# A change to a kernel

A Trainium2 kernel in raw Bass. Each change is traced through the code before it is run; then its result is given, and at the end why.

## The inputs

From the reference program:

~~~python
kernel_name = 'mk_prb_d1_jaxref_r8_2d1c0c'
~~~

The reference program's inputs, by name, type and shape:

~~~text
L0_attn_x: float32 [32, 256, 128]
L0_attn_wq: float32 [16, 128, 8]
L0_attn_bq: float32 [16, 1, 8]
L0_attn_wk: float32 [16, 128, 8]
L0_attn_bk: float32 [16, 1, 8]
L0_attn_wv: float32 [16, 128, 8]
L0_attn_bv: float32 [16, 1, 8]
L0_attn_wo: float32 [128, 128]
L0_attn_bo: float32 [128]
L0_ffn_W_r: float32 [128, 128]
L0_ffn_W_k: float32 [128, 128]
L0_ffn_W_v: float32 [128, 128]
L0_ffn_mu_r: float32 [128]
L0_ffn_mu_k: float32 [128]
~~~

## The kernel

This version passes the check below. Parts that the changes do not touch are left out, as marked.

~~~python
from contextlib import ExitStack
import concourse.bass as bass
from concourse import mybir
F32 = mybir.dt.float32
BF16 = mybir.dt.bfloat16
ALU = mybir.AluOpType
ACT = mybir.ActivationFunctionType
AX_X = mybir.AxisListType.X
P = 128
B, S, D = 32, 256, 128
H = 16
E = D // H
ST = S // P
SCALE = float(E) ** -0.5
EPS = 1e-5
G = 4
NG = H // G
SW = 32
VW = SW // 2
MW = VW + E + 1
# ... lines 21 to 23 left out
KS = TERMS * E
RG = P // 2
KE = KS + 3
Q_SLOTS = {"h": (0, 3, 1), "m": (3, 6, 2), "l": (4, 5, 1)}
K_SLOTS = {"h": (2, 5, 1), "m": (0, 6, 5), "l": (1, 2, 1)}
SPILLS = 5
HALF = H // 2
# ... lines 31 to 37 stand in the diff
WARM = 9
MAX_BANK = (0, 1, 2, 0, 1, 2, 0, 1, 0, 2, 1, 0, 2, 1, 0, 2)
def before_in_bank(v):
    return next(i for i in (*range(v - 1, -1, -1), *range(H - 1, v, -1)) if MAX_BANK[i] == MAX_BANK[v])
def rows_of(u):
    return u // HALF, (u % HALF) // 2, u % 2
def split_attention_ffn_kernel(nc, x, weights, columns, bo, out):
# ... lines 45 to 47 left out
    with ExitStack() as ctx:
        def sb(name, shape, dt=F32):
            return ctx.enter_context(nc.sbuf_tensor(name, shape, dt))
        def psum(name, shape, dt=F32):
            return ctx.enter_context(nc.psum_tensor(name, shape, dt))
        def sem(name):
            return ctx.enter_context(nc.semaphore(name))
        w = sb("w", [P, 7, D])
        col = sb("col", [P, 5])
        bo_all = sb("bo_all", [P, D])
        ident = sb("ident", [P, P])
        ident16 = sb("ident16", [P, P], BF16)
        x_in = [sb(f"x_in{i}", [P, ST, D]) for i in range(TURN)]
# ... lines 61 to 67 left out
        xn = sb("xn", [P, ST, D])
        xn_t = [sb(f"xn_t{i}", [P, 1 + S]) for i in range(TURN)]
        qk_h = sb("qk_h", [P, 2, S], BF16)
        qk_rest = sb("qk_rest", [P, 2, S])
        qk_m = sb("qk_m", [P, 2, S], BF16)
        qk_l = sb("qk_l", [P, 2, S], BF16)
# ... lines 74 to 76 left out
        zeros = sb("zeros", [P, ST, 2, PR])
        max_parts = [sb(f"max_parts{i}", [P, ST, 2, 3, PR], BF16) for i in range(2)]
        shift = [sb(f"shift{i}", [2 * 3 * PR, S], BF16) for i in range(2)]
# ... lines 80 to 87 stand in the diff
        gate = sb("gate", [P, ST * D])
        act_r = sb("act_r", [P, S])
        act_sq = sb("act_sq", [P, S])
        ffn = sb("ffn", [P, ST * D])
        x_bo = [sb(f"x_bo{i}", [P, ST, D]) for i in range(TURN)]
        rest = [sb(f"rest{i}", [P, ST * D]) for i in range(2)]
        projected = sb("projected", [P, ST * D])
        y = [sb(f"y{i}", [P, ST * D]) for i in range(2)]
# ... lines 96 to 102 stand in the diff
        ident_zero, ident_made, consts_made = sem("ident_zero"), sem("ident_made"), sem("consts_made")
        k_filled = [sem(f"k_filled{i}") for i in range(2)]
        val_made = sem("val_made")
        x_in_done = [sem(f"x_in_done{i}") for i in range(TURN)]
# ... lines 107 to 113 stand in the diff
        m_done, l_done = sem("m_done"), sem("l_done")
        spill_done = sem("spill_done")
        ops_in = [sem(f"ops_in{i}") for i in range(2)]
        max_scores = [sem(f"max_scores{u}") for u in range(H)]
        max_done = [sem(f"max_done{u}") for u in range(H)]
        max_h = [sem(f"max_h{i}") for i in range(2)]
        max_rest1 = [sem(f"max_rest1_{i}") for i in range(2)]
        max_m = [sem(f"max_m{i}") for i in range(2)]
        max_split = [sem(f"max_split{i}") for i in range(2)]
        shift_psum = [sem(f"shift_psum{i}") for i in range(2)]
        shift_done = [sem(f"shift_done{i}") for i in range(2)]
        shift_in = [sem(f"shift_in{i}") for i in range(2)]
        exp_scores = [sem(f"exp_scores{u}") for u in range(H)]
# ... lines 127 to 135 stand in the diff
                                                         sem("gate_done"))
        act_sq_done, ffn_psum, ffn_done = sem("act_sq_done"), sem("ffn_psum"), sem("ffn_done")
        x_bo_done, rest_done, y_done = sem("x_bo_done"), sem("rest_done"), sem("y_done")
        out_done = [sem(f"out_done{i}") for i in range(2)]
        N_WEIGHT_DMAS = 3
        def after(eng, semaphore, count):
            if not isinstance(count, int) or count > 0:
                eng.wait_ge(semaphore, count)
        def steps(eng, step, transfers=()):
            def straight(t):
                def n(d):
                    return min(t + d + 1, B)
                step(t, t % TURN, n, lambda d, m: 16 * m * n(d), lambda d: 16 * min((t + d) // 2 + 1, B // 2),
                     lambda d: 16 * min((t + d) // TURN + 1, B // TURN), lambda d: 0 <= t + d < B)
            for t in range(T_FIRST, TURN * LOOP[0]):
                straight(t)
            with eng.Fori(*LOOP) as k:
                done = {j: eng.compute_val(k * TURN + (j + 1)) for j in range(-3, TURN + 5)}
                transferred = {(j, m): eng.compute_val(k * (16 * m * TURN) + 16 * m * (j + 1))
                               for m in transfers for j in range(-1, TURN + 2)}
                pair = {j: eng.compute_val(k * (8 * TURN) + 16 * (j + 1)) for j in range(-2, TURN // 2 + 2)}
                quad = {j: eng.compute_val(k * 16 + 16 * (j + 1)) for j in range(0, 3)}
                for c in range(TURN):
                    step(k * TURN + c, c, lambda d, c=c: done[c + d], lambda d, m, c=c: transferred[c + d, m],
                         lambda d, c=c: pair[(c + d) // 2], lambda d, c=c: quad[(c + d) // TURN], lambda d: True)
            for t in range(TURN * LOOP[1], T_LAST + 1):
                straight(t)
        x_dram = x.rearrange("b (n p) d -> b p n d", p=P)
        out_dram = out.rearrange("b (n p) d -> b p n d", p=P)
        block = ctx.enter_context(nc.Block())
        @block.sync
        def _(sp):
            def load_x(b, parity):
                return sp.dma_start(x_in[parity][:, :, :], x_dram[b]).then_inc(x_in_done[parity], 16)
            load_x(0, 0)
            sp.dma_start(w[:, :, :], weights).then_inc(weights_in, 16)
            sp.dma_start(col[:, :], columns).then_inc(weights_in, 16)
            sp.dma_start(bo_all[:, :], bo.partition_broadcast(P)).then_inc(weights_in, 16)
            for b in range(1, TURN):
                load_x(b, b)
            def load_ops(half, p, spilled, before):
                after(sp, spill_done, spilled)
                after(sp, ops_in[half], before)
                for r in range(2):
                    src = spill[p].rearrange("a s (e g pr) c -> g (s e) a (pr c)", e=E, pr=PR)[2 * half + r]
                    sp.dma_start(ops[p][RG * r:RG * r + KS, half], src).then_inc(ops_in[half], 16)
            def load_shift(half, p, count, before):
                after(sp, shift_done[half], count)
                after(sp, shift_in[half], before)
                for r in range(2):
                    sp.dma_start(ops[p][RG * r + KS:RG * r + KE, half, 0],
                                 shift[half][3 * PR * r:3 * PR * (r + 1), :]).then_inc(shift_in[half], 16)
            def spill_l(p, n):
                slots = (Q_SLOTS["l"][0], TERMS + K_SLOTS["l"][0])
                sp.wait_ge(l_done, n(2))
                dst = spill[p].rearrange("a s p c -> (a s) p c")[slots[0]:slots[1] + 1:slots[1] - slots[0]]
                sp.dma_start(dst.rearrange("a p c -> p a c"), qk_l[:, :, :]).then_inc(spill_done, 16)
            def spill_part(p, part, tile, made, n):
                for a, slots in ((1, K_SLOTS[part]), (0, Q_SLOTS[part])):
                    sp.wait_ge(made[a], n(2))
                    dst = spill[p, a, slots[0]:slots[1]:slots[2]].rearrange("s p c -> p s c")
                    src = tile[:, a, :].unsqueeze(1).broadcast_to([P, len(range(*slots)), S])
                    sp.dma_start(dst, src).then_inc(spill_done, 16)
            def step(t, c, n, moved, paired, quad, live):
                p = c % 2
                if live(4) and live(0):
                    sp.wait_ge(x_bo_done, n(0))
                    sp.wait_ge(xn_done, n(0))
                    load_x(t + 4, c)
                if live(1):
                    after(sp, exp_scores[H - 1], n(-1))
                    load_ops(1, 1 - p, moved(1, SPILLS), moved(0, 2))
                if live(2):
                    after(sp, ops_in[0], moved(0, 2))
                    after(sp, ops_in[1], moved(0, 2))
                    after(sp, spill_done, moved(1, SPILLS))
                    spill_part(p, "h", qk_h, h_done, n)
                if live(0):
                    load_shift(1, p, n(0), moved(-1, 2))
                if live(2):
                    spill_part(p, "m", qk_m, (m_done, m_done), n)
                    spill_l(p, n)
                    after(sp, exp_scores[HALF - 1], n(0))
                    if not live(0):
                        sp.wait_ge(k_filled[p], 1)
# ... lines 221 to 230 stand in the diff
        @block.gpsimd
        def _(pool):
            nc.gpsimd.memset(ident[:, :], 0.0).then_inc(ident_zero, 1)
            pool.wait_ge(ident_zero, 1)
            nc.gpsimd.affine_select(out=ident[:, :], in_=ident[:, :], compare_op=ALU.not_equal, fill=1.0, base=0,
                                    pattern=[[-1, P]], channel_multiplier=1).then_inc(ident_made, 1)
            nc.gpsimd.memset(ops[1][:, :, 1, :, :], 1.0).then_inc(k_filled[1], 1)
            pool.wait_ge(consts_made, 1)
            def split_max(half, count, before):
                m, zero = neg_max[half], zeros[:, :, :, :]
                part = [max_parts[half][:, :, :, j, :] for j in range(3)]
                last_unit = HALF * (half + 1) - 1
                after(pool, max_done[last_unit], count)
                after(pool, shift_psum[half], before)
                nc.gpsimd.tensor_tensor(part[0], m[:, :, :, :], zero, ALU.add).then_inc(max_h[half], 1)
                pool.wait_ge(max_h[half], count)
                nc.gpsimd.tensor_tensor(max_rest[half][:, :, :, :], m[:, :, :, :], part[0],
                                        ALU.subtract).then_inc(max_rest1[half], 1)
                pool.wait_ge(max_rest1[half], count)
                nc.gpsimd.tensor_tensor(part[1], max_rest[half][:, :, :, :], zero, ALU.add).then_inc(max_m[half], 1)
                pool.wait_ge(max_m[half], count)
                nc.gpsimd.tensor_tensor(part[2], max_rest[half][:, :, :, :], part[1],
                                        ALU.subtract).then_inc(max_split[half], 1)
            def step(t, c, n, moved, paired, quad, live):
# ... lines 255 to 261 stand in the diff
                    after(pool, rest_done, n(-2))
                    nc.gpsimd.tensor_tensor(x_bo[(c + 2) % TURN][:, :, :], x_in[(c + 2) % TURN][:, :, :],
                                            bo_all[:, :].unsqueeze(1).broadcast_to([P, ST, D]),
                                            ALU.add).then_inc(x_bo_done, 1)
                if live(3) and live(2):
                    for i in range(ST):
                        last = nc.gpsimd.tensor_scalar(xn[:, i, :], x_in[(c + 3) % TURN][:, i, :], moments[:, i, 0:1],
                                                       rstd[:, i:i + 1], ALU.subtract, ALU.mult)
                    last.then_inc(xn_done, 1)
                if live(2):
# ... lines 272 to 281 stand in the diff
                    nc.gpsimd.tensor_tensor(qk_l[:, :, :], qk_rest[:, :, :], qk_m[:, :, :],
                                            ALU.subtract).then_inc(l_done, 1)
                if live(-1):
                    pool.wait_ge(ffn_done, n(-1))
                    after(pool, y_done, n(-3))
                    pool.wait_ge(x_bo_done, n(-1))
                    nc.gpsimd.tensor_tensor(rest[1 - p][:, :], ffn[:, :],
                                            x_bo[(c - 1) % TURN][:, :, :].rearrange("p n d -> p (n d)"),
                                            ALU.add).then_inc(rest_done, 1)
                if live(1):
                    split_max(0, n(1), n(0))
                if live(2):
                    src = xn_t[(c + 2) % TURN]
                    prev, cur = src[:, 0:S], src[:, 1:1 + S]
                    mix = mixed_x[p]
                    pool.wait_ge(xn_t_done, n(2))
                    after(pool, mu_dx_done, n(1))
                    nc.gpsimd.tensor_tensor(dx[:, :], cur, prev, ALU.subtract).then_inc(dx_done, 1)
                    pool.wait_ge(dx_done, n(2))
                    after(pool, gate_psum, n(0))
                    nc.gpsimd.tensor_tensor(mix[:, :, :], dx[:, :].unsqueeze(1).broadcast_to([P, 2, S]),
                                            col[:, C_MUR:C_MUK + 1].unsqueeze(2).broadcast_to([P, 2, S]),
                                            ALU.mult).then_inc(mu_dx_done, 1)
# ... lines 305 to 322 stand in the diff
        @block.scalar
        def _(act):
            act.wait_ge(consts_made, 1)
            nc.scalar.activation(scratch[:, :], minus_half[:, :], ACT.Exp).then_inc(tables_in, 1)
            act.wait_ge(weights_in, 16 * N_WEIGHT_DMAS)
            def move_shift(half, bank, count, before):
# ... lines 329 to 334 stand in the diff
                if a == 1:
                    after(act, spill_done, moved(1, SPILLS))
                nc.scalar.activation(qk_h[:, a, :], bank[:, 0:S], ACT.Identity,
# ... lines 338 to 344 stand in the diff
                for u in range(H):
                    if live(0):
                        g = u // G
# ... lines 348 to 350 left out
                        nc.scalar.activation(probs[g % 2][:, u % G, :, :], bank_exp[u % 2][:, :, :], ACT.Exp,
                                             scale=SCALE).then_inc(exp_done[u], 1)
                    if u == 1 and live(0):
                        move_shift(1, near, n(0), moved(-1, 2))
                    if u == 1 and live(-1):
                        act.wait_ge(mix_psum[NG - 1], n(-1))
                        nc.scalar.copy(mixed[:, :, :], bank_val[:, :, :]).then_inc(mixed_done, 1)
# ... lines 358 to 375 stand in the diff
                            act.wait_ge(val_made, 1)
# ... lines 377 to 389 stand in the diff
            for i in range(TURN):
                nc.vector.memset(xn_t[i][:, 0:1], 0.0)
            nc.vector.memset(zeros[:, :, :, :], 0.0)
            nc.vector.memset(eps[:, :], EPS)
            nc.vector.memset(minus_half[:, :], -0.5).then_inc(consts_made, 1)
            nc.vector.memset(bank_val[:, :, :], 0.0)
            nc.vector.memset(ops[0][:, :, 1, :, :], 1.0).then_inc(k_filled[0], 1)
            def fill_constants():
                nc.vector.tensor_scalar(w[:, W_VV, :], w[:, W_VV, :], 0.5, None, ALU.mult)
                nc.vector.tensor_copy(ident16[:, :], ident[:, :]).then_inc(consts_made, 1)
                for i in range(2):
                    blocks = val[i][:, :, :, :, :].rearrange("p n k b w -> p (n k) b w")
                    nc.vector.memset(blocks[:, :, :, 0:E], 0.0)
                    nc.vector.memset(blocks[:, :, :, E + 1:VW], 0.0)
                    nc.vector.memset(blocks[:, :, 1, E:E + 1], 0.0)
                    last = nc.vector.memset(blocks[:, :, 0:3:2, E:E + 1], 1.0)
                last.then_inc(val_made, 1)
            def take_high(a, bank, count, before):
                dve.wait_ge(h_done[a], count)
                after(dve, l_done, before)
                nc.vector.scalar_tensor_tensor(out=qk_rest[:, a, :], in0=bank[:, 0:S],
                                               scalar=col[:, C_BQ + a:C_BQ + a + 1], in1=qk_h[:, a, :],
                                               op0=ALU.add, op1=ALU.subtract).then_inc(qk_rest_done[a], 1)
            def normalise_first():
                dve.wait_ge(rstd_done, 1)
                for i in range(ST):
                    last = nc.vector.tensor_scalar(xn[:, i, :], x_in[0][:, i, :], moments[:, i, 0:1],
                                                   rstd[:, i:i + 1], ALU.subtract, ALU.mult)
                last.then_inc(xn_done, 1)
            def split_first():
                dve.wait_ge(qk_rest_done[0], 1)
                dve.wait_ge(qk_rest_done[1], 1)
                nc.vector.tensor_copy(qk_m[:, :, :], qk_rest[:, :, :]).then_inc(m_done, 1)
                dve.wait_ge(m_done, 1)
# ... lines 424 to 431 stand in the diff
                        dve.wait_ge(stats_done, n(4))
                        after(dve, xn_done, n(3))
                    if live(ahead):
                        hf, pr, r = rows_of(v ^ 1)
                        dve.wait_ge(max_scores[v], n(ahead))
                        if v % HALF == 0:
                            after(dve, max_split[hf], n(ahead - 1))
                        nc.vector.tensor_reduce(out=neg_max[hf][:, :, r, pr], in_=bank_max[MAX_BANK[v]][:, :, :], axis=AX_X,
                                                op=ALU.max, negate=True).then_inc(max_done[v], 1)
                    if u == 1 and live(2):
                        take_high(0, far, n(2), n(1))
# ... lines 443 to 469 stand in the diff
                        last.then_inc(moments_done, 1)
                        if not live(3):
                            normalise_first()
# ... lines 473 to 476 left out
                    if u == 15 and live(3):
                        take_high(1, far, n(3), n(2))
            steps(dve, step, (SPILLS,))
        @block.tensor
# ... lines 481 to 487 stand in the diff
                    pe.wait_ge(val_done, count)
                    after(pe, mixed_done, before)
                fresh = g % 2 == 0
                for i in range(ST):
                    for j in range(G):
                        weights = val[parity][:, i, G * (g // 2) + j].rearrange("p b w -> p (b w)")
                        last = nc.tensor.matmul(bank_val[SW * j:SW * j + MW, g // 2, :],
                                                weights[:, 0:MW] if fresh else weights[:, VW:VW + MW],
                                                probs[g % 2][:, j, i, :], start=(fresh and i == 0),
                                                stop=(not fresh and i == ST - 1))
                last.then_inc(mix_psum[g], 1)
            def transpose_shift(half, bank):
                for st in range(ST):
                    last = nc.tensor.transpose(shift_in_bank(bank)[:, st * P:(st + 1) * P],
                                               max_parts[half][:, st].rearrange("p r j k -> p (r j k)"),
                                               ident16[:, :])
# ... lines 504 to 524 stand in the diff
                    max_hf, max_pr, _ = rows_of(v)
                    if live(0):
# ... lines 527 to 533 stand in the diff
                            pe.wait_ge(ops_in[max_hf], moved(ahead, 2))
                        last_in_bank = before_in_bank(v)
                        after(pe, max_done[last_in_bank], n(ahead) if last_in_bank < v else n(ahead - 1))
                    for i in range(ST):
                        if live(0):
                            rows = slice(RG * r, RG * r + KE)
                            exp_mm = nc.tensor.matmul(bank_exp[r][:, i, :], ops[p][rows, hf, 1, pr, i * P:(i + 1) * P],
                                                      ops[p][rows, hf, 0, pr, :], start=True, stop=True)
                        if live(ahead) and not live(0):
                            rows, of = slice(RG * r, RG * r + KS), ops[(p + ahead) % 2]
                            nc.tensor.matmul(bank_exp[r][:, i, :], of[rows, max_hf, 0, max_pr, i * P:(i + 1) * P],
                                             of[rows, max_hf, 1, max_pr, :], start=True, stop=True)
                        if live(ahead):
                            rows, of = slice(RG * (1 - r), RG * (1 - r) + KS), ops[(p + ahead) % 2]
                            max_mm = nc.tensor.matmul(bank_max[MAX_BANK[v]][:, i, :],
                                                      of[rows, max_hf, 0, max_pr, i * P:(i + 1) * P],
                                                      of[rows, max_hf, 1, max_pr, :], start=True, stop=True)
                    if live(0):
# ... lines 552 to 614 stand in the diff
                                                    start=True, stop=True)
                        last.then_inc(val_psum, 1)
# ... lines 617 to 630 stand in the diff
                        project(c, n, live)
            steps(pe, step, (2,))
def kernel(L0_attn_x, L0_attn_wq, L0_attn_bq, L0_attn_wk, L0_attn_bk, L0_attn_wv, L0_attn_bv, L0_attn_wo, L0_attn_bo,
           L0_ffn_W_r, L0_ffn_W_k, L0_ffn_W_v, L0_ffn_mu_r, L0_ffn_mu_k):
    import numpy as np
    import concourse.bacc as bacc
    from concourse.bass_utils import run_bass_kernel_spmd
    def by_rows(a):
# ... lines 639 to 652 stand in the diff
    args = [nc.dram_tensor(name, a.shape, mybir.dt.from_np(a.dtype), kind="ExternalInput").ap()
            for name, a in arrays.items()]
    args.append(nc.dram_tensor("y_out", (B, S, D), F32, kind="ExternalOutput").ap())
# ... lines 656 to 658 left out
~~~

## The check

Each version is built for the chip and then run in the instruction-level simulator with its race detector on. The run must end, and the outputs must be finite and agree with the reference within bounds. A version can fail by a data race, a semaphore race, a deadlock, NaN or inf, wrong values, a read of memory that it has not written, or a refusal by the build. The simulator fills memory that was never written with NaN and refuses most reads of bytes that still belong to an earlier tile. The race detector takes semaphore waits and drains, with what follows from them, as order. Queue order serves between TensorE's matmuls and transposes, except in the row-tile case below; on another engine it does not order a compute instruction's write after an earlier compute instruction's read, whatever the distance. It also counts as data races, when nothing orders them, two engines on one PSUM bank and 32-partition quadrant, reads included; two matmuls from different row tiles of one tiling mode into one bank and quadrant; and two Pool instructions in which different Q7 cores both read or both write the same 16 partitions, the cores being counted from each operand's start partition. A wait on an engine's compute instruction covers its earlier compute instructions. Most reads of SBUF or PSUM bytes last written under another tensor's name are refused, padding included.

## Change 1, to the kernel above

~~~diff
--- before.py
+++ after.py
@@ -31,7 +31,7 @@
 PR = HALF // 2
 W_Q, W_K, W_V, W_O, W_R, W_KK, W_VV = range(7)
 C_BQ, C_BK, C_BV, C_MUR, C_MUK = range(5)
-T_FIRST, T_LAST = -4, B
+T_FIRST, T_LAST = -4, B + 1
 TURN = 4
 LOOP = (1, 7)
 LEAD = 2
@@ -80,8 +80,8 @@
         probs = [sb(f"probs{i}", [P, G, ST, S]) for i in range(2)]
         val = [sb(f"val{i}", [P, ST, H // 2, 3, VW]) for i in range(2)]
         mixed = sb("mixed", [P, 2, S])
-        inv_den = sb("inv_den", [P, ST * H])
-        att = sb("att", [P, ST * H, E])
+        inv_den = sb("inv_den", [P, 2, H])
+        att = sb("att", [P, H, 2, E])
         att_t = sb("att_t", [P, S])
         dx = sb("dx", [P, S])
         mixed_x = [sb(f"mixed_x{i}", [P, 2, S]) for i in range(2)]
@@ -96,7 +96,7 @@
         bank_max = [psum(f"bank_max{i}", [P, ST, S]) for i in range(3)]
         bank_exp = [psum(f"bank_exp{i}", [P, ST, S]) for i in range(2)]
         bank_val = psum("bank_val", [P, 2, S])
-        misc = [psum(f"misc{i}", [P, 2 * S]) for i in range(2)]
+        misc = psum("misc", [P, 2, 2 * S])
         def shift_in_bank(bank):
             return bank[0:2 * 3 * PR, 0:S // 2].bitcast(BF16)
         weights_in = sem("weights_in")
@@ -107,7 +107,8 @@
         stats_done, moments_done, var_done, rstd_done = (sem("stats_done"), sem("moments_done"), sem("var_done"),
                                                          sem("rstd_done"))
         tables_in = sem("tables_in")
-        xn_done, xn_t_psum, xn_t_done = sem("xn_done"), sem("xn_t_psum"), sem("xn_t_done")
+        xn_done, xn_t_done = sem("xn_done"), sem("xn_t_done")
+        xn_t_psum = [sem(f"xn_t_psum{r}") for r in range(2)]
         qk_psum = [sem(f"{a}_psum") for a in "qk"]
         h_done = [sem(f"{a}_h_done") for a in "qk"]
         qk_rest_done = [sem(f"{a}_rest_done") for a in "qk"]
@@ -127,9 +128,10 @@
         exp_done = [sem(f"exp_done{u}") for u in range(H)]
         val_psum, val_done = sem("val_psum"), sem("val_done")
         mix_psum = [sem(f"mix_psum{g}") for g in range(NG)]
-        mixed_done, tokens_psum = sem("mixed_done"), sem("tokens_psum")
+        mixed_done, tokens_psum = sem("mixed_done"), [sem(f"tokens_psum{r}") for r in range(2)]
         inv_done, att_done = sem("inv_done"), sem("att_done")
-        att_t_psum, att_t_done, wo_psum = sem("att_t_psum"), sem("att_t_done"), sem("wo_psum")
+        att_t_done, wo_psum = sem("att_t_done"), sem("wo_psum")
+        att_t_psum = [sem(f"att_t_psum{r}") for r in range(2)]
         wo_done = sem("wo_done")
         dx_done, mu_dx_done, mix_tokens_done = sem("dx_done"), sem("mu_dx_done"), sem("mix_tokens_done")
         hidden_psum, gate_psum, act_r_done, gate_done = (sem("hidden_psum"), sem("gate_psum"), sem("act_r_done"),
@@ -221,10 +223,10 @@
                     load_ops(0, p, moved(2, SPILLS), moved(1, 2))
                 if live(1):
                     load_shift(0, 1 - p, n(1), moved(0, 2))
-                if live(-1):
-                    sp.wait_ge(y_done, n(-1))
-                    sp.dma_start(out_dram[t - 1], y[1 - p][:, :].rearrange("p (n d) -> p n d", n=ST)).then_inc(
-                        out_done[1 - p], 16)
+                if live(-2):
+                    sp.wait_ge(y_done, n(-2))
+                    sp.dma_start(out_dram[t - 2], y[p][:, :].rearrange("p (n d) -> p n d", n=ST)).then_inc(
+                        out_done[p], 16)
             steps(sp, step, (2, SPILLS))
             for i in range(2):
                 sp.wait_ge(out_done[i], 16 * (B // 2))
@@ -255,7 +257,8 @@
                 p = c % 2
                 if live(3) and live(2):
                     pool.wait_ge(rstd_done, n(3))
-                    after(pool, xn_t_psum, n(2))
+                    after(pool, xn_t_psum[0], n(2))
+                    after(pool, xn_t_psum[1], n(2))
                 if live(2):
                     if not live(1):
                         pool.wait_ge(weights_in, 16 * N_WEIGHT_DMAS)
@@ -272,10 +275,6 @@
                     pool.wait_ge(qk_rest_done[0], n(2))
                     pool.wait_ge(qk_rest_done[1], n(2))
                     after(pool, spill_done, moved(1, SPILLS))
-                if live(0):
-                    pool.wait_ge(act_r_done, n(0))
-                    after(pool, ffn_psum, n(-1))
-                    nc.gpsimd.tensor_tensor(act_sq[:, :], act_r[:, :], act_r[:, :], ALU.mult).then_inc(act_sq_done, 1)
                 if live(2) and live(1):
                     nc.gpsimd.tensor_copy(qk_m[:, :, :], qk_rest[:, :, :]).then_inc(m_done, 1)
                     pool.wait_ge(m_done, n(2))
@@ -305,18 +304,21 @@
                     pool.wait_ge(mu_dx_done, n(2))
                     nc.gpsimd.tensor_tensor(mix[:, :, :], mix[:, :, :], prev.unsqueeze(1).broadcast_to([P, 2, S]),
                                             ALU.add).then_inc(mix_tokens_done, 1)
+                if live(1):
+                    pool.wait_ge(act_r_done, n(1))
+                    after(pool, ffn_psum, n(0))
+                    nc.gpsimd.tensor_tensor(act_sq[:, :], act_r[:, :], act_r[:, :], ALU.mult).then_inc(act_sq_done, 1)
                 if live(4):
                     pool.wait_ge(moments_done, n(4))
                     after(pool, xn_done, n(3))
                     nc.gpsimd.tensor_tensor(var_eps[:, :], moments[:, :, 1], eps[:, :], ALU.add).then_inc(var_done, 1)
                     pool.wait_ge(var_done, n(4))
                     nc.gpsimd.tensor_tensor(rstd[:, :], var_eps[:, :], minus_half[:, :], ALU.pow).then_inc(rstd_done, 1)
-                if live(-1):
-                    pool.wait_ge(wo_done, n(-1))
-                    pool.wait_ge(rest_done, n(-1))
-                    after(pool, out_done[1 - p], paired(-3))
-                    nc.gpsimd.tensor_tensor(y[1 - p][:, :], projected[:, :], rest[1 - p][:, :],
-                                            ALU.add).then_inc(y_done, 1)
+                if live(-2):
+                    pool.wait_ge(wo_done, n(-2))
+                    pool.wait_ge(rest_done, n(-2))
+                    after(pool, out_done[p], paired(-4))
+                    nc.gpsimd.tensor_tensor(y[p][:, :], projected[:, :], rest[p][:, :], ALU.add).then_inc(y_done, 1)
                 if live(1):
                     split_max(1, n(1), n(0))
             steps(pool, step, (SPILLS,))
@@ -329,6 +331,8 @@
                 act.wait_ge(shift_psum[half], count)
                 after(act, shift_in[half], before)
                 nc.scalar.copy(shift[half][:, :], shift_in_bank(bank)).then_inc(shift_done[half], 1)
+            def by_rows_of_tokens(a):
+                return a.rearrange("p (n r c) -> p r n c", r=2, c=RG)
             def move_qk(a, bank, n, moved):
                 act.wait_ge(qk_psum[a], n(2))
                 after(act, qk_rest_done[a], n(1))
@@ -338,7 +342,7 @@
                                      bias=col[:, C_BQ + a:C_BQ + a + 1]).then_inc(h_done[a], 1)
             def step(t, c, n, moved, paired, quad, live):
                 p = c % 2
-                near, far = misc[p], misc[1 - p]
+                near, far = misc[:, p, :], misc[:, 1 - p, :]
                 if live(2):
                     move_qk(1, near, n, moved)
                     move_qk(0, far, n, moved)
@@ -358,18 +362,8 @@
                     if u == 3 and live(0):
                         act.wait_ge(gate_psum, n(0))
                         after(act, ffn_done, n(-1))
-                        nc.scalar.activation(gate[:, :], near[:, 0:S], ACT.Tanh, scale=0.5).then_inc(gate_done, 1)
-                    if u == 7 and live(3):
-                        act.wait_ge(xn_t_psum, n(3))
-                        nc.scalar.copy(xn_t[(c + 3) % TURN][:, 1:1 + S], near[:, S:2 * S]).then_inc(xn_t_done, 1)
-                    if u == 7 and live(-1):
-                        act.wait_ge(att_t_psum, n(-1))
-                        after(act, wo_psum, n(-2))
-                        nc.scalar.activation(att_t[:, :], far[:, 0:S], ACT.Identity,
-                                             bias=col[:, C_BV:C_BV + 1]).then_inc(att_t_done, 1)
-                    if u == 9 and live(1):
-                        move_shift(0, far, n(1), moved(0, 2))
-                    if u == 11 and live(1):
+                        nc.scalar.activation(gate[:, :], far[:, S:2 * S], ACT.Tanh, scale=0.5).then_inc(gate_done, 1)
+                    if u == 7 and live(1):
                         act.wait_ge(val_psum, n(1))
                         act.wait_ge(hidden_psum, n(1))
                         if not live(0):
@@ -377,13 +371,26 @@
                         nc.scalar.copy(val[1 - p][:, :, :, 0:3:2, 0:E].rearrange("p n k s e -> p (n k) s e"),
                                        far[:, 0:S].rearrange("p (k s e) -> p k s e", s=2, e=E)).then_inc(
                             val_done, 1)
-                    if u == 11 and live(-1):
-                        act.wait_ge(wo_psum, n(-1))
-                        after(act, y_done, n(-2))
-                        nc.scalar.copy(projected[:, :], near[:, 0:ST * D]).then_inc(wo_done, 1)
-                    if u == 13 and live(1):
                         after(act, act_sq_done, n(0))
                         nc.scalar.activation(act_r[:, :], far[:, S:2 * S], ACT.Relu).then_inc(act_r_done, 1)
+                    if u == 9 and live(1):
+                        move_shift(0, near, n(1), moved(0, 2))
+                    if u == 11 and live(3):
+                        act.wait_ge(xn_t_psum[0], n(3))
+                        act.wait_ge(xn_t_psum[1], n(3))
+                        nc.scalar.copy(by_rows_of_tokens(xn_t[(c + 3) % TURN][:, 1:1 + S]),
+                                       misc[:, :, 0:P].rearrange("p r (n c) -> p r n c", c=RG)).then_inc(xn_t_done, 1)
+                    if u == 11 and live(-1):
+                        act.wait_ge(att_t_psum[0], n(-1))
+                        act.wait_ge(att_t_psum[1], n(-1))
+                        after(act, wo_psum, n(-2))
+                        nc.scalar.activation(by_rows_of_tokens(att_t[:, :]),
+                                             misc[:, :, P:2 * P].rearrange("p r (n c) -> p r n c", c=RG), ACT.Identity,
+                                             bias=col[:, C_BV:C_BV + 1]).then_inc(att_t_done, 1)
+                    if u == 11 and live(-2):
+                        act.wait_ge(wo_psum, n(-2))
+                        after(act, y_done, n(-3))
+                        nc.scalar.copy(projected[:, :], near[:, S:S + ST * D]).then_inc(wo_done, 1)
             steps(act, step, (2, SPILLS))
         @block.vector
         def _(dve):
@@ -424,8 +431,8 @@
                 nc.vector.tensor_tensor(qk_l[:, :, :], qk_rest[:, :, :], qk_m[:, :, :], ALU.subtract).then_inc(l_done, 1)
             def step(t, c, n, moved, paired, quad, live):
                 p = c % 2
-                near, far = misc[p], misc[1 - p]
-                by_head = far[:, :].rearrange("p (k w) -> p k w", w=VW)
+                near, far = misc[:, p, :], misc[:, 1 - p, :]
+                by_head = misc[:, :, 0:S].rearrange("p r (k w) -> p r k w", w=VW)
                 for u in range(H):
                     v, ahead = (u + LEAD) % H, 1 + (u + LEAD) // H
                     if u == 11 and live(4):
@@ -443,27 +450,28 @@
                         if not live(1):
                             split_first()
                     if u == 5 and live(-1):
-                        dve.wait_ge(tokens_psum, n(-1))
-                        nc.vector.reciprocal(inv_den[:, :], by_head[:, :, E]).then_inc(inv_done, 1)
+                        dve.wait_ge(tokens_psum[0], n(-1))
+                        dve.wait_ge(tokens_psum[1], n(-1))
+                        nc.vector.reciprocal(inv_den[:, :, :], by_head[:, :, :, E]).then_inc(inv_done, 1)
                         dve.wait_ge(inv_done, n(-1))
-                        after(dve, att_t_psum, n(-2))
-                        nc.vector.tensor_tensor(att[:, :, :], by_head[:, :, 0:E],
-                                                inv_den[:, :].unsqueeze(2).broadcast_to([P, ST * H, E]),
+                        after(dve, att_t_psum[0], n(-2))
+                        after(dve, att_t_psum[1], n(-2))
+                        nc.vector.tensor_tensor(att[:, :, :, :].rearrange("p k r e -> p r k e"), by_head[:, :, :, 0:E],
+                                                inv_den[:, :, :].unsqueeze(3).broadcast_to([P, 2, H, E]),
                                                 ALU.mult).then_inc(att_done, 1)
-                    if u == 7 and live(4):
+                    if u == 7 and live(0):
+                        dve.wait_ge(ffn_psum, n(0))
+                        dve.wait_ge(gate_done, n(0))
+                        after(dve, rest_done, n(-1))
+                        nc.vector.scalar_tensor_tensor(out=ffn[:, :], in0=gate[:, :], scalar=1.0,
+                                                       in1=near[:, S:2 * S], op0=ALU.add,
+                                                       op1=ALU.mult).then_inc(ffn_done, 1)
+                    if u == 9 and live(4):
                         dve.wait_ge(x_in_done[c], quad(4))
                         after(dve, moments_done, n(3))
                         for i in range(ST):
                             last = nc.vector.bn_stats(stats[:, i, :], x_in[c][:, i, :])
                         last.then_inc(stats_done, 1)
-                    if u == 9 and live(0):
-                        dve.wait_ge(ffn_psum, n(0))
-                        dve.wait_ge(gate_done, n(0))
-                        after(dve, xn_t_done, n(3))
-                        after(dve, rest_done, n(-1))
-                        nc.vector.scalar_tensor_tensor(out=ffn[:, :], in0=gate[:, :], scalar=1.0,
-                                                       in1=near[:, 0:S], op0=ALU.add,
-                                                       op1=ALU.mult).then_inc(ffn_done, 1)
                     if u == 11 and live(4):
                         for i in range(ST):
                             last = nc.vector.bn_aggr(moments[:, i, :], stats[:, i, :])
@@ -481,7 +489,7 @@
         def _(pe):
             pe.wait_ge(ident_made, 1)
             for _ in range(WARM):
-                nc.tensor.matmul(misc[0][:, 0:P], ident[:, :], ident[:, :], start=True, stop=True)
+                nc.tensor.matmul(misc[:, 0, 0:P], ident[:, :], ident[:, :], start=True, stop=True)
             def mix_values(g, count, before, parity):
                 pe.wait_ge(exp_done[G * g + G - 1], count)
                 if g == 0:
@@ -504,21 +512,17 @@
                 last.then_inc(shift_psum[half], 1)
             def project(c, n, live):
                 moving = xn_t[(c + 3) % TURN][:, 1:1 + S]
-                near, far = misc[c % 2], misc[1 - c % 2]
+                near, far = misc[:, c % 2, :], misc[:, 1 - c % 2, :]
                 pe.wait_ge(xn_t_done, n(3))
                 if not live(2):
                     pe.wait_ge(weights_in, 16 * N_WEIGHT_DMAS)
-                after(pe, val_done, n(1))
-                after(pe, act_r_done, n(1))
-                if not live(1):
-                    after(pe, qk_rest_done[0], n(2))
+                after(pe, att_t_done, n(-1))
                 nc.tensor.matmul(far[:, 0:S], w[:, W_K, :], moving, start=True, stop=True).then_inc(qk_psum[1], 1)
-                after(pe, wo_done, n(-1))
-                after(pe, ffn_done, n(0))
+                after(pe, wo_done, n(-2))
                 nc.tensor.matmul(near[:, 0:S], w[:, W_Q, :], moving, start=True, stop=True).then_inc(qk_psum[0], 1)
             def step(t, c, n, moved, paired, quad, live):
                 p = c % 2
-                near, far = misc[p], misc[1 - p]
+                near, far = misc[:, p, :], misc[:, 1 - p, :]
                 for u in range(H):
                     hf, pr, r = rows_of(u)
                     v, ahead = (u + LEAD) % H, 1 + (u + LEAD) // H
@@ -527,7 +531,7 @@
                         if u % HALF == 0:
                             pe.wait_ge(shift_in[hf], moved(0, 2))
                         after(pe, exp_done[(u - 2) % H], n(0) if u >= 2 else n(-1))
-                    if u == HALF and live(2) and not live(1):
+                    if u == 12 and live(2) and not live(1):
                         project(c, n, live)
                     if live(ahead):
                         if v % HALF == 0:
@@ -552,63 +556,51 @@
                         exp_mm.then_inc(exp_scores[u], 1)
                     if live(ahead):
                         max_mm.then_inc(max_scores[v], 1)
+                    if u == 1 and live(-1):
+                        mix_values(3, n(-1), n(-2), 1 - p)
                     if u == 1 and live(0):
                         pe.wait_ge(max_split[1], n(0))
-                        pe.wait_ge(act_r_done, n(0))
                         after(pe, qk_rest_done[1], n(2))
+                        if not live(2):
+                            after(pe, att_t_done, n(-2))
                         transpose_shift(1, near)
-                    if u == 1 and live(-1):
-                        mix_values(3, n(-1), n(-2), 1 - p)
                     if u == 3 and live(0):
-                        pe.wait_ge(shift_done[1], n(0))
+                        after(pe, qk_rest_done[0], n(2))
+                        if not live(2):
+                            after(pe, wo_done, n(-3))
                         for i in range(ST):
-                            last = nc.tensor.matmul(near[:, i * D:(i + 1) * D],
+                            last = nc.tensor.matmul(far[:, S + i * D:S + (i + 1) * D],
                                                     mixed_x[p][:, 0, i * P:(i + 1) * P], w[:, W_R, :],
                                                     start=True, stop=True)
                         last.then_inc(gate_psum, 1)
+                        pe.wait_ge(shift_done[1], n(0))
+                        pe.wait_ge(act_sq_done, n(0))
+                        after(pe, mixed_done, n(-1))
+                        for i in range(ST):
+                            last = nc.tensor.matmul(near[:, S + i * D:S + (i + 1) * D], act_sq[:, i * P:(i + 1) * P],
+                                                    w[:, W_VV, :], start=True, stop=True)
+                        last.then_inc(ffn_psum, 1)
                     if u == 3 and live(-1):
-                        pe.wait_ge(mixed_done, n(-1))
-                        after(pe, qk_rest_done[0], n(2))
-                        after(pe, wo_done, n(-2))
+                        if not live(0):
+                            pe.wait_ge(mixed_done, n(-1))
+                            after(pe, att_t_done, n(-2))
+                            after(pe, wo_done, n(-3))
                         for st in range(ST):
                             for i in range(2):
                                 k = ST * st + i
-                                last = nc.tensor.transpose(far[:, k * P:(k + 1) * P],
-                                                           mixed[:, i, st * P:(st + 1) * P], ident[:, :])
-                        last.then_inc(tokens_psum, 1)
+                                for r in range(2):
+                                    rows = slice(RG * r, RG * (r + 1))
+                                    last = nc.tensor.transpose(misc[:, r, k * RG:(k + 1) * RG],
+                                                               mixed[rows, i, st * P:(st + 1) * P], ident[rows, rows])
+                                    if k == 2 * ST - 1:
+                                        last.then_inc(tokens_psum[r], 1)
                     if u == 5 and live(0):
                         mix_values(0, n(0), n(-1), p)
-                    if u == 7 and live(0):
-                        pe.wait_ge(act_sq_done, n(0))
-                        pe.wait_ge(gate_done, n(0))
-                        for i in range(ST):
-                            last = nc.tensor.matmul(near[:, i * D:(i + 1) * D], act_sq[:, i * P:(i + 1) * P],
-                                                    w[:, W_VV, :], start=True, stop=True)
-                        last.then_inc(ffn_psum, 1)
-                    if u == 7 and live(3):
-                        pe.wait_ge(xn_done, n(3))
-                        after(pe, qk_rest_done[1], n(2))
-                        for i in range(ST):
-                            last = nc.tensor.transpose(near[:, S + i * P:S + (i + 1) * P], xn[:, i, :], ident[:, :])
-                        last.then_inc(xn_t_psum, 1)
-                    if u == 7 and live(-1):
-                        pe.wait_ge(att_done, n(-1))
-                        for st in range(ST):
-                            last = nc.tensor.transpose(far[:, st * P:(st + 1) * P],
-                                                       att[:, st * H:(st + 1) * H].rearrange("p k e -> p (k e)"),
-                                                       ident[:, :])
-                        last.then_inc(att_t_psum, 1)
-                    if u == 9 and live(0):
-                        mix_values(1, n(0), n(-1), p)
-                    if u == 9 and live(1):
-                        pe.wait_ge(max_split[0], n(1))
-                        after(pe, att_t_done, n(-1))
-                        after(pe, qk_rest_done[0], n(2))
+                    if u == 7 and live(1):
+                        after(pe, gate_done, n(0))
+                        after(pe, att_done, n(-1))
                         if not live(0):
-                            pe.wait_ge(consts_made, 2)
-                        transpose_shift(0, far)
-                    if u == 11 and live(1):
-                        pe.wait_ge(shift_done[0], n(1))
+                            after(pe, qk_rest_done[0], n(2))
                         for i in range(ST):
                             last = nc.tensor.matmul(far[:, i * D:(i + 1) * D],
                                                     xn_t[(c + 1) % TURN][:, 1 + i * P:1 + (i + 1) * P], w[:, W_V, :],
@@ -617,14 +609,51 @@
                         pe.wait_ge(mix_tokens_done, n(1))
                         nc.tensor.matmul(far[:, S:2 * S], w[:, W_KK, :], mixed_x[1 - p][:, 1, :],
                                          start=True, stop=True).then_inc(hidden_psum, 1)
-                    if u == 11 and live(-1):
-                        pe.wait_ge(att_t_done, n(-1))
+                    if u == 9 and live(0):
+                        mix_values(1, n(0), n(-1), p)
+                    if u == 9 and live(1):
+                        pe.wait_ge(max_split[0], n(1))
                         after(pe, ffn_done, n(0))
-                        after(pe, xn_t_done, n(3))
-                        for i in range(ST):
-                            last = nc.tensor.matmul(near[:, i * D:(i + 1) * D], att_t[:, i * P:(i + 1) * P],
-                                                    w[:, W_O, :], start=True, stop=True)
-                        last.then_inc(wo_psum, 1)
+                        if not live(0):
+                            after(pe, qk_rest_done[1], n(2))
+                            pe.wait_ge(consts_made, 2)
+                        transpose_shift(0, near)
+                    if u == 11 and (live(3) or live(-2)):
+                        after(pe, shift_done[0], n(1))
+                        after(pe, val_done, n(1))
+                        after(pe, act_r_done, n(1))
+                        after(pe, att_done, n(-1))
+                        if not live(1):
+                            after(pe, gate_done, n(0))
+                            after(pe, ffn_done, n(0))
+                        if not live(0):
+                            after(pe, qk_rest_done[0], n(2))
+                            after(pe, qk_rest_done[1], n(2))
+                        if live(3):
+                            pe.wait_ge(xn_done, n(3))
+                        if live(-2):
+                            pe.wait_ge(att_t_done, n(-2))
+                            for i in range(ST):
+                                last = nc.tensor.matmul(near[:, S + i * D:S + (i + 1) * D], att_t[:, i * P:(i + 1) * P],
+                                                        w[:, W_O, :], start=True, stop=True)
+                            last.then_inc(wo_psum, 1)
+                        if live(3):
+                            for i in range(ST):
+                                for r in range(2):
+                                    rows = slice(RG * r, RG * (r + 1))
+                                    last = nc.tensor.transpose(misc[:, r, i * RG:(i + 1) * RG], xn[rows, i, :],
+                                                               ident[rows, rows])
+                                    if i == ST - 1:
+                                        last.then_inc(xn_t_psum[r], 1)
+                        if live(-1):
+                            for st in range(ST):
+                                for r in range(2):
+                                    rows = slice(RG * r, RG * (r + 1))
+                                    of = att[rows, st * HALF:(st + 1) * HALF].rearrange("p k r e -> p (k r e)")
+                                    last = nc.tensor.transpose(misc[:, r, P + st * RG:P + (st + 1) * RG], of,
+                                                               ident[rows, rows])
+                                    if st == ST - 1:
+                                        last.then_inc(att_t_psum[r], 1)
                     if u == 13 and live(0):
                         mix_values(2, n(0), n(-1), p)
                     if u == 15 and live(3) and (live(1) or not live(2)):
@@ -639,14 +668,16 @@
         return a.reshape(2, PR, 2, -1, E).transpose(3, 4, 0, 2, 1).reshape(-1, D)
     def by_strips(a):
         return a.reshape(2, 2, G, *a.shape[1:]).transpose(0, 2, 1, *range(3, a.ndim + 2)).reshape(a.shape)
+    def by_halves(a):
+        return a.reshape(2, 2, 2, 2, *a.shape[1:]).transpose(0, 3, 1, 2, *range(4, a.ndim + 3)).reshape(a.shape)
     def by_heads(a):
         return by_strips(a).transpose(1, 0, 2).reshape(-1, D)
-    wo = by_strips(np.asarray(L0_attn_wo).T.reshape(H, E, D)).reshape(D, D)
+    wo = by_halves(np.asarray(L0_attn_wo).T.reshape(H, E, D)).reshape(D, D)
     weights = np.stack([by_rows(np.asarray(L0_attn_wq)), by_rows(np.asarray(L0_attn_wk)),
                         by_heads(np.asarray(L0_attn_wv)), wo, np.asarray(L0_ffn_W_r).T,
                         np.asarray(L0_ffn_W_k).T, np.asarray(L0_ffn_W_v).T], axis=1)
     columns = np.stack([by_rows(np.asarray(L0_attn_bq))[0], by_rows(np.asarray(L0_attn_bk))[0],
-                        by_heads(np.asarray(L0_attn_bv))[0], np.asarray(L0_ffn_mu_r), np.asarray(L0_ffn_mu_k)], axis=1)
+                        by_halves(np.asarray(L0_attn_bv).reshape(H, E)).reshape(D), np.asarray(L0_ffn_mu_r), np.asarray(L0_ffn_mu_k)], axis=1)
     arrays = {"x": np.asarray(L0_attn_x), "weights": weights, "columns": columns, "bo": np.asarray(L0_attn_bo)}
     arrays = {name: np.ascontiguousarray(a) for name, a in arrays.items()}
     nc = bacc.Bacc("TRN2", target_bir_lowering=False, num_devices=1)
~~~

### Trace

1. Hunks in order.
- `T_LAST` becomes B+1 = 33.
- `inv_den` becomes [P,2,H] and `att` [P,H,2,E], same bytes.
- `misc` becomes one PSUM tensor [P,2,512] fp32, two banks.
- `xn_t_psum`, `tokens_psum`, `att_t_psum` become pairs of semaphores.
- SP stores `y[p]` to `out_dram[t - 2]`.
- Pool: waits on both `xn_t_psum`; `act_sq` moves later, for batch t+1; `y` lags by 2.
- ACT: gate reads far[S:]; val copy and relu at u7; shift 0 from near at u9; xn_t, att_t, projected copies at u11.
- DVE: `by_head` spans both banks; ffn at u7; bn_stats at u9.
- PE: `project` waits; new order at u1, u3, u7, u9, u11; transposes split into two row tiles, bank r each; prologue `project` at u12.
- Host: `by_halves` for wo and bv.

2. Row tiles. The Trainium skill, page "PSUM — Partial Sum Buffer", states that different row tiles may not access one bank at the same time and that software must order them. Within the new transposes, r=0 (rows 0:64) writes bank 0 and r=1 writes bank 1, so they never meet. Across groups of 64-row transposes (u3, u11, next u3), each bank always gets the same row tile. The neighbours are full 128-row matmuls: ffn into near before the u3 transposes, wo into near before the u11 transposes. These are of another tiling mode, and the bank rule is worded for one mode. The byte overlaps across modes need a separate test: u3 transposes write columns 0:256 of both banks, ffn and gate write 256:512, disjoint. The near bytes of `transpose_shift(1)` are ordered by `shift_done[1]`.

3. Near bank, steady trip t=10 (p=0, near = bank 0).
- K of batch 12 was written in trip 9; ACT reads it in `move_qk(1)`, DVE in `take_high(1)`, which waits `h_done`.
- u1: PE waits `qk_rest_done[1]` n(2)=13, then writes the shift. ACT reads.
- u3: PE waits `shift_done[1]` 11, writes ffn and tokens. DVE reads tokens at u5 after both `tokens_psum`, ffn at u7.
- u9: PE waits `ffn_done` 11, which covers the earlier DVE att read, then writes shift 0. ACT reads.
- u11: PE waits `shift_done[0]` 12, writes wo, xn, att. ACT reads projected last; `project` waits `wo_done` n(-2)=9 before the Q matmul.
ACT's first u11 copy waits only `xn_t_psum`, while PE continues with the att transposes. That is taken up in step 5.

4. Far bank (bank 1), same trip, u3 to u7. PE waits `qk_rest_done[0]` 13, then writes gate to far[S:] and increments `gate_psum`. ACT then runs `activation(gate, far[:, S:2 * S], Tanh)` after only `gate_psum` and `ffn_done`. Does PE write this bank again before that read ends? After the gate matmuls PE waits `shift_done[1]` n(0), `act_sq_done` n(0) and `mixed_done` n(-1). The ACT increments among these come from u1, before the tanh at u3. `act_sq_done` n(0) comes from Pool in trip 9, following the relu of trip 9. None covers the tanh. PE then issues the token transposes into `misc[:, r, k * RG:(k + 1) * RG]` for r = 0 and 1, so it writes bank 1 on all 128 partitions. No `gate_done` wait stands before them; the first is `after(pe, gate_done, n(0))` at u7. In the other direction the tanh does not wait `tokens_psum`. Indirectly, ACT's exp at u3 waits on scores issued before the gate matmuls, and `ffn_done` n(-1) belongs to trip 9. The PE write of far[0:256] and the ACT read of far[256:512] are therefore unordered on one bank and all four quadrants. The cited page states that disjoint columns of one bank still collide. In the old code gate sat in near and tokens in far only. The conflict needs live(0) and live(-1), so it first arises at t=1 (p=1, far = bank 0, written by r=0).

The DVE token read at u5 touches the same bank. It waits `tokens_psum` only. `max_scores` for v=7 comes from PE u5's head, which waits `exp_done[3]`, and that exp precedes the tanh on ACT. This is a second unordered pair, ACT read against DVE read.

5. u11. PE order: wo, xn transposes (increment `xn_t_psum[r]`), att transposes into `misc[:, r, P + st * RG:...]`. ACT waits `xn_t_psum[0]` and `[1]` at n(3), then reads `misc[:, :, 0:P]` in both banks. The `att_t_psum` waits come only after that copy. The exp at u11 waited on scores issued before these transposes. So ACT reads both banks while PE may still write columns 128:256 of them. This needs live(3) and live(-1) inside the block, again from t=1, later in the trip than step 4.

6. Prologue. t=-3, u11: live(3) holds; n(1), n(-1), n(0), n(2) are ≤ 0; PE waits `xn_done` 1, transposes after the WARM matmuls; u15 projects batch 0. t=-2: u11 waits both `qk_rest_done` at 1, transposes batch 1, and u12 projects after `xn_t_done` 2, so the move from u8 to u12 matches the later xn_t copy. t=-1: u7 waits `qk_rest_done[0]` 2 and writes val and hidden; u9 waits `qk_rest_done[1]` 2. t=0: `act_sq_done` 1 comes from Pool at t=-1 after the relu; the tanh meets no token transposes. No wait cycle shows in these trips, so t=1 is reachable.

7. Counts at the end. `out_dram[t - 2]` runs t=2..33, batches 0..31; `y[p]` has the parity of t-2. `paired(-4)` needs `pair[-2]`, in `range(-2, ...)`; at t=10 it is the fourth store on parity 0, 64. In the loop k=2, c=2 gives 64+16·(−1+1)=64, which agrees. `done[c-3]` reaches -3, present. `wo_psum` at n(-2) counts batch t-2, and `att_t` is rewritten after `wo_psum` n(-2), issued earlier in the same PE block. `rest[1 - p]` at t waits `y_done` n(-3), produced by Pool in trip t-1. These close.

8. Shapes and space. `misc` still takes two banks, total 3+2+1+2 = 8. `by_head` is [P,2,16,16]; `inv_den` [P,2,16] matches; `of` is [64,128] giving a [128,64] output. `near[:, S:S + ST * D]` is 256:512, inside the bank. Six more semaphores leave the total within the kernel's limit. The ACT operands spanning two banks step along the free dimension only. The exact head order of `by_halves` is not traced further, since a race precedes any value check. Parts of the exp waits (lines 348 to 350) are left out.

9. Weighing. Prologue and t=0 appear ordered. At t=1, u3, the tanh read of far and the token transposes into the same bank have no semaphore chain either way; the DVE token read and the u11 copy add further pairs. The detector judges by order, not by timing, so the finding holds on every schedule. The forecast is a PSUM bank conflict reported as a data race at t=1.

Verdict before the run: it fails with a data race (chance of passing: 4 in 100).

### Result

The version failed with a data race.

~~~text
PsumBankConflict: PSUM bank conflict (core 0): Activation READ(misc) and the earlier PE WRITE(misc) both use PSUM bank 6, partitions 0-31, and nothing orders them: the earlier instruction is PE instruction #246 and engine Activation is only synchronized with PE instructions through #237.
Prior Instruction I-3342 :  PE Matmult out=[dt.float32@misc_set+192:[[1024, 128], [1, 64]]] in=[dt.float32@ident_set:[[128, 64], [1, 64]], dt.float32@mixed_set+384:[[512, 64], [1, 128]]] start_tensor_calc=True stop_tensor_calc=True is_transpose=True tile_size=(64, 128) tile_position=(0, 0)  update:S[tokens_psum0]++1
Current Instruction I-1403 : ACT Activation wait:S[ffn_done]>=1 out=[dt.float32@gate_set:[[256, 128], [1, 256]]] in=[dt.float32@misc_set+256:[[1024, 128], [1, 256]], 0, 0.5, 0] func=ActivationFunctionType.Tanh  update:S[gate_done]++1
~~~

## Trying a fix

Step 4 found this: bank 6, I-3342 is an r=0 token transpose, I-1403 the tanh, and PE #246 lies beyond #237. The repair tried here holds the u3 transposes for `gate_done`, which also orders DVE's read, and step 5's copy for both `att_t_psum`.

~~~diff
--- before.py
+++ after.py
@@ -379,4 +379,6 @@
                         act.wait_ge(xn_t_psum[0], n(3))
                         act.wait_ge(xn_t_psum[1], n(3))
+                        after(act, att_t_psum[0], n(-1))
+                        after(act, att_t_psum[1], n(-1))
                         nc.scalar.copy(by_rows_of_tokens(xn_t[(c + 3) % TURN][:, 1:1 + S]),
                                        misc[:, :, 0:P].rearrange("p r (n c) -> p r n c", c=RG)).then_inc(xn_t_done, 1)
@@ -582,4 +584,5 @@
                         last.then_inc(ffn_psum, 1)
                     if u == 3 and live(-1):
+                        after(pe, gate_done, n(0))
                         if not live(0):
                             pe.wait_ge(mixed_done, n(-1))
~~~

The tanh now precedes the token transposes, and DVE's token read follows both. The u11 copy follows every transpose of its trip. Neither wait should close a cycle: the tanh needs only the gate matmuls and older work, and the att transposes need no later ACT result. At t=32 `n(0)` stays 32, already reached; before t=1 `n(-1)` skips the new ACT waits. A race hidden behind these, or a wrong value, remains the risk. Chance of passing: 83 in 100.

The patched version passed the check.

The run confirms that the patched version ends and agrees with the reference (not run on a chip). It cures the fault: PE now waits for the tanh before a token transpose can reach its bank. It gives up two overlaps: the tanh with the token transposes, also those into `near`, and the `xn_t` copy with the attention transposes. No run tested the ACT waits at u11 alone, so that hunk is not proven.

## Why change 1 failed

The deciding rule is the check's: two engines on one PSUM bank and quadrant need an order, even on disjoint columns. The Trainium skill, page "PSUM — Partial Sum Buffer", states that such an overlap raises `PSUM_COLLISION` and mostly gives the reader wrong data, so on a chip the tanh could read wrong data where the two overlap (not run).

Before the change, gate and `xn_t` sat in `near`, tokens and `att_t` in `far`, on separate banks.

The trace in hindsight. Step 4 decided it, with the right pair, trip t=1, bank and row tile r=0. One count is false: step 8 writes "Six more semaphores", but three pairs replace three single semaphores, so the change adds three; the limit is kept either way.

The two further faults are absent from the patched version. The DVE token read now follows the tanh through `gate_done` and `tokens_psum`, and the u11 copy of step 5 follows the waits on `att_t_psum`. Whether either would fail alone is not run.

The result settles step 6: t=1 is reached with no earlier report. Steps 4 and 5 took the exp waits, which are left out, to be on score matmuls; "through #237" agrees for step 4. Step 8 left `by_halves` untraced; the passing run now compares its outputs with the reference.

To carry over. When a change moves an access to another PSUM bank or spreads it over more banks, list every TensorE, ScalarE and VectorE access to each bank that it now touches. Check that semaphore waits or drains, directly or through a chain, order each access against the other engines' accesses to the same bank and 32-partition quadrant, not only against the producer of its own columns.
